# A change to a kernel

A Trainium2 kernel in raw Bass. Each change is traced through the code before it is run; then its result is given, and at the end why.

## The inputs

The reference program's inputs, by name, type and shape:

~~~text
x: float32 [16, 64, 256]
ctx_1024: float32 [16, 1601, 256]
L0_xattn_Wq: float32 [256, 1024]
L0_xattn_Wk: float32 [256, 1024]
L0_xattn_Wv: float32 [256, 1024]
L0_xattn_Wo: float32 [1024, 256]
L0_attn_qkv_w: float32 [768, 256]
L0_attn_qkv_b: float32 [768]
L0_attn_out_w: float32 [256, 256]
L0_attn_out_b: float32 [256]
L0_ffn_gate_w: float32 [8, 256]
L0_ffn_gate_bias: float32 [8]
L0_ffn_w1: float32 [8, 256, 256]
L0_ffn_w3: float32 [8, 256, 256]
L0_ffn_w2: float32 [8, 256, 256]
L0_ffn_sw1: float32 [512, 256]
L0_ffn_sw3: float32 [512, 256]
L0_ffn_sw2: float32 [256, 512]
~~~

## The kernel

This version passes the check below. Parts that the changes do not touch are left out, as marked.

~~~python
from contextlib import ExitStack
import numpy as np
import concourse.bass as bass
from concourse import mybir
ALU = mybir.AluOpType
ACT = mybir.ActivationFunctionType
AX = mybir.AxisListType
F32 = mybir.dt.float32
F32R = mybir.dt.float32r
P = 128
NB, T, D, S = 16, 64, 256, 1601
H, DH = 16, 64
KT = D // P
TOK = NB * T
NT = TOK // P
NU = 2 * NB
NC = -(-S // P)
CW = [P] * (NC - 1) + [S - (NC - 1) * P]
SP = 1602
HQ = 8 * T
LAG = 3
NP_, NH_ = 4, 4
BANK = [0, 1, 2] * 4 + [1]
BANK_AGO = [4, 2, 4] + [3] * 9 + [2]
PIECES = [(0, 384), (384, 384), (768, 384), (1152, SP - 1152)]
PV_GROUPS = [(0, 3), (3, 3), (6, 3), (9, 3), (12, 1)]
SCALE = DH ** -0.5
EPS = 1e-5
H2, DH2 = 16, 16
SCALE2 = DH2 ** -0.5
NE, NSH, INTER = 8, 2, 256
NX = NE + NSH
BIG = 1e30
def cross_attention(nc, x, ctxT, ctx, Wq, WkT, Wv, Wo, ident_d, ident, x1, stats, mv, lnt):
    with ExitStack() as stack:
        def sb(name, shape, dt=F32):
            return stack.enter_context(nc.sbuf_tensor(name, shape, dt))
        def sem(name):
            return stack.enter_context(nc.semaphore(name))
        sT = sb("sT", [P, NC, HQ])
        pex = sb("pex", [P, NP_, HQ])
        pT_hi = sb("pT_hi", [P, NH_, HQ], F32R)
        pT_lo = sb("pT_lo", [P, NH_, HQ], F32R)
        ctx_raw = sb("ctx_raw", [P, 7, D])
        ctx_hi = sb("ctx_hi", [P, NC, D], F32R)
        ctx_lo = sb("ctx_lo", [P, NC, D], F32R)
        ctxT_raw = sb("ctxT_raw", [P, KT, PIECES[2][1] + PIECES[3][1]])
        ctxT_hi = sb("ctxT_hi", [P, KT, SP], F32R)
# ... lines 49 to 59 left out
        cmax = sb("cmax", [P, 4])
        acc = sb("acc", [P, HQ])
        rinv = sb("rinv", [P, 4 * T])
        pcT = sb("pcT", [P, KT, HQ])
        attT = sb("attT", [P, H // 2, 2, T])
        ones = sb("ones", [P, T])
        ps_s = stack.enter_context(nc.psum_tensor("ps_s", [P, 3, 512], F32))
        ps_o = stack.enter_context(nc.psum_tensor("ps_o", [P, KT, 512], F32))
        ps_c = stack.enter_context(nc.psum_tensor("ps_m", [P, 512], F32))
        ps_x = stack.enter_context(nc.psum_tensor("ps_x", [P, 512], F32))
        ps_y = stack.enter_context(nc.psum_tensor("ps_y", [P, 512], F32))
        x_in = [sem("x_first_in"), sem("x_rest_in")]
        wq_in = [sem(f"wq_in{h}") for h in range(2)]
        wk_in = [sem(f"wk_in{h}") for h in range(2)]
        ident_in = sem("ident_in")
        wvo_in = sem("wvo_in")
        ctxT_in = [sem(f"ctxT_in{j}") for j in range(4)]
        ctx_in = [sem(f"ctx_in{g}") for g in range(5)]
        pad_set = sem("pad_set")
        ln_chain = sem("ln_chain")
        ln_var = sem("ln_var")
        ln_root = sem("ln_root")
        xn_ready = sem("xn_ready")
        xt_ps = sem("xt_ps")
        xT_ready = sem("xT_ready")
        q_ps = sem("q_ps")
        qx_ready = sem("qx_ready")
        qy_ready = sem("qy_ready")
        qk_ps = sem("qk_ps")
        qk_hi_ready = sem("qk_hi_ready")
        qk_ready = sem("qk_ready")
        ctxT_hi_ready = sem("ctxT_hi_ready")
        ctxT_ready = sem("ctxT_ready")
        ctx_hi_ready = sem("ctx_hi_ready")
        ctx_ready = sem("ctx_ready")
        s_ps = sem("s_ps")
        s_ready = sem("s_ready")
        max_done = sem("max_done")
        maxT_ps = sem("maxT_ps")
        cmax_ready = sem("cmax_ready")
        cmax_ps = sem("cmax_ps")
        sub_done = sem("sub_done")
        exp_done = sem("exp_done")
        hi_done = sem("hi_done")
        lo_done = sem("lo_done")
        acc_done = sem("acc_done")
        sum_ps = sem("sum_ps")
        rinv_ready = sem("rinv_ready")
        pv_done = sem("pv_done")
        pc0_ready = sem("pc0_ready")
        pc1_ready = sem("pc1_ready")
        att_ps = sem("att_ps")
        att_ready = sem("att_ready")
        out_ps = sem("out_ps")
        out_ready = sem("out_ready")
        x1_stats_ready = sem("x1_stats_ready")
        def wait(eng, s, count):
            if not isinstance(count, int) or count > 0:
                eng.wait_ge(s, count)
        def over_slots(eng, slot):
            for u0 in range(2):
                for c in range(NC):
                    slot(0, u0, c)
            with eng.Fori(0, NU // 8 - 1) as i:
                for u0 in range(2, 10):
                    for c in range(NC):
                        slot(i * 2, u0, c)
            for u0 in range(NU - 6, NU + 2):
                for c in range(NC):
                    slot(0, u0, c)
        def scored(u0):
            return u0 < NU
        def weighed(u0):
            return 1 <= u0 <= NU
        def finished(u0):
            return u0 >= 2
        def next_q(u0):
            return u0 % 4 == 2 and u0 < NU - 2
        def next_qk(u0):
            return u0 % 4 in (0, 3) and u0 < NU - 1
        def qk_half(u0):
            return u0 % 4 != 3
        def has_out(u0):
            return u0 >= 5 and u0 % 4 == 1
        def keys(c):
            return slice(P * c, P * c + CW[c])
        def ctxT_place(j):
            return ctxT_raw[:, :, 384 * (j % 2):384 * (j % 2) + PIECES[j][1]]
        def ctx_place(g):
            c, n = PV_GROUPS[g]
            k = 6 if g == 4 else 3 * (g % 2)
            return ctx_raw[0:CW[c], k:k + n, :]
        def even_odd(a):
            return a[:, 0:4 * T], a[:, 4 * T:8 * T]
# ... lines 154 to 156 left out
        def _(sp):
            ctxT_v = ctxT.rearrange("b (t p) s -> b p t s", p=P)
            ctx_v = ctx[:, 0:(NC - 1) * P, :].rearrange("b (c p) d -> b p c d", p=P)
            def load_ctxT(b, j):
                k, w = PIECES[j][0], min(PIECES[j][1], S - PIECES[j][0])
                sp.dma_start(ctxT_place(j)[:, :, 0:w],
                             ctxT_v[bass.ds(b, 1), :, :, k:k + w].rearrange("b p t s -> p (b t) s")
                             ).then_inc(ctxT_in[j], 16)
            def load_ctx(b, g):
                c, n = PV_GROUPS[g]
                if c < NC - 1:
                    sp.dma_start(ctx_place(g), ctx_v[bass.ds(b, 1), :, c:c + n, :].rearrange("b p c d -> p (b c) d")
                                 ).then_inc(ctx_in[g], 16)
                else:
                    sp.dma_start(ctx_place(g), ctx[bass.ds(b, 1), P * c:S, :].rearrange("b p d -> p b d")
                                 ).then_inc(ctx_in[g], 16)
# ... lines 173 to 176 left out
            def load_wq(h):
                sp.dma_start(wq[:, :, 512 * h:512 * h + 512], Wq_v[:, :, 512 * h:512 * h + 512]).then_inc(wq_in[h], 16)
            def load_wkT(h):
                sp.dma_start(wkT[:, 4 * h:4 * h + 4, :], WkT_v[:, 4 * h:4 * h + 4, :]).then_inc(wk_in[h], 16)
# ... lines 181 to 186 left out
            sp.dma_start(x1[:, 1:NT, :], x_tiles[:, 1:NT, :]).then_inc(x_in[1], 16)
            for j in range(2, 4):
                sp.wait_ge(ctxT_ready, j - 1)
                load_ctxT(0, j)
            for g in (0, 1, 4):
                load_ctx(0, g)
            sp.dma_start(wv[:], Wv.rearrange("(t p) n -> p t n", p=P)).then_inc(wvo_in, 16)
            sp.dma_start(wo[:], Wo.rearrange("(t p) n -> p t n", p=P)).then_inc(wvo_in, 16)
            for g in range(2, 4):
                sp.wait_ge(ctx_ready, g - 1)
                load_ctx(0, g)
            with sp.Fori(0, NB - 1) as b:
                for j in range(4):
                    sp.wait_ge(ctxT_ready, b * 4 + (j + 3))
                    load_ctxT(b + 1, j)
                for g in (0, 1, 4, 2, 3):
                    sp.wait_ge(ctx_ready, b * 5 + {0: 3, 1: 4, 4: 5, 2: 6, 3: 7}[g])
                    load_ctx(b + 1, g)
        @block.gpsimd
        def _(pool):
            pool.memset(ctxT_place(3)[:, :, S - SP:], 0.0).then_inc(pad_set, 1)
            pool.memset(ones[:], 1.0).then_inc(pad_set, 1)
            def split_ctxT(b, j):
                k, w = PIECES[j]
                pool.wait_ge(ctxT_hi_ready, b * 4 + j + 1)
                pool.tensor_tensor(ctxT_lo[:, :, k:k + w], ctxT_place(j),
                                   ctxT_hi[:, :, k:k + w].bitcast(F32), ALU.subtract).then_inc(ctxT_ready, 1)
            def split_ctx(b, g):
                c, n = PV_GROUPS[g]
                w = CW[c]
                pool.wait_ge(ctx_hi_ready, b * 5 + g + 1)
                pool.tensor_tensor(ctx_lo[0:w, c:c + n, :], ctx_place(g),
                                   ctx_hi[0:w, c:c + n, :].bitcast(F32), ALU.subtract).then_inc(ctx_ready, 1)
            for j in range(4):
                split_ctxT(0, j)
            def slot(i, u0, c):
                if u0 % 2 == 0 and 2 <= u0 < NU and c == 0:
                    split_ctxT(i * 2 + u0 // 2, 3)
                if u0 % 2 == 0 and u0 < NU and c in (6, 9, 12):
                    split_ctx(i * 2 + u0 // 2, c // 3 - 2)
                if u0 % 2 == 1 and u0 < NU and c in (2, 4):
                    split_ctx(i * 2 + u0 // 2, c // 2 + 2)
                if u0 % 2 == 1 and u0 < NU - 1 and c in (3, 6, 9):
                    split_ctxT(i * 2 + (u0 + 1) // 2, c // 3 - 1)
                if weighed(u0):
                    w = CW[c]
                    m0, m = NC * (u0 - 1) + c, i * (4 * NC) + (NC * (u0 - 1) + c)
                    pool.wait_ge(hi_done, m + 1)
                    pool.tensor_tensor(pT_lo[0:w, m0 % NH_, :], pex[0:w, m0 % NP_, :],
                                       pT_hi[0:w, m0 % NH_, :].bitcast(F32), ALU.subtract).then_inc(lo_done, 1)
            over_slots(pool, slot)
        @block.scalar
        def _(act):
            def roots(k, tiles):
                act.wait_ge(ln_var, k + 1)
                act.activation(lnt[:, 1, tiles], lnt[:, 0, tiles], ACT.Sqrt).then_inc(ln_root, 1)
            def split_ctxT(b, j):
                k, w = PIECES[j]
                act.wait_ge(ctxT_in[j], b * 16 + 16)
                act.activation(ctxT_hi[:, :, k:k + w], ctxT_place(j), ACT.Copy).then_inc(ctxT_hi_ready, 1)
            def split_ctx(b, g):
                c, n = PV_GROUPS[g]
                w = CW[c]
                act.wait_ge(ctx_in[g], b * 16 + 16)
                act.activation(ctx_hi[0:w, c:c + n, :], ctx_place(g), ACT.Copy).then_inc(ctx_hi_ready, 1)
            def take_xT(k):
                act.wait_ge(xt_ps, k + 1)
                act.activation(xT[:].rearrange("p t q -> p (t q)"), ps_x[:, 0:KT * P], ACT.Copy).then_inc(xT_ready, 1)
            def take_q(k, ps):
                act.wait_ge(q_ps, k * 2 + 2)
                act.activation(qT[:, 4:8, :].rearrange("p m q -> p (m q)"), ps[:], ACT.Copy).then_inc(qy_ready, 1)
            def take_qk(k, g, t, pss):
                act.wait_ge(qk_ps, k * 4 + (2 * g + t + 1))
                for o, ps in enumerate(pss):
                    act.activation(qk_hi[:, g, t, :, 4 * T * o:4 * T * o + 4 * T],
                                   ps[:].rearrange("p (b q) -> p b q", b=2), ACT.Copy, scale=SCALE
                                   ).then_inc(qk_hi_ready, 1)
            roots(0, slice(0, 1))
# ... lines 265 to 273 left out
            def slot(i, u0, c):
                n, n0, w = i * (4 * NC) + (NC * u0 + c), NC * u0 + c, CW[c]
                m, m0 = i * (4 * NC) + (NC * (u0 - 1) + c), NC * (u0 - 1) + c
                if next_qk(u0) and c in (8, 11):
                    take_qk(i + (u0 + 1) // 4, qk_half(u0), c // 11, (ps_x, ps_y))
                if finished(u0) and c == 2:
                    act.wait_ge(pv_done, i * (4 * NC) + NC * (u0 - 1))
                    act.activation(pcT[:, 0, :], ps_o[:, 0, :], ACT.Copy).then_inc(pc0_ready, 1)
                if scored(u0):
                    if c == 0:
                        act.wait_ge(s_ps, n + 1)
                    else:
                        act.wait_ge(max_done, i * 48 + (12 * u0 + c))
                    if weighed(u0):
                        act.wait_ge(sub_done, m + 1)
                    act.activation(sT[0:w, c, :], ps_s[0:w, BANK[c], :], ACT.Copy).then_inc(s_ready, 1)
                if weighed(u0):
                    act.wait_ge(sub_done, m + 1)
                    act.activation(pex[0:w, m0 % NP_, :], pex[0:w, m0 % NP_, :], ACT.Exp).then_inc(exp_done, 1)
                    act.wait_ge(exp_done, m + 1)
                    wait(act, pv_done, m + 1 - NH_)
                    act.activation(pT_hi[0:w, m0 % NH_, :], pex[0:w, m0 % NP_, :], ACT.Copy).then_inc(hi_done, 1)
                if u0 % 2 == 0 and 2 <= u0 < NU and c == 0:
                    act.wait_ge(s_ps, n)
                    split_ctxT(i * 2 + u0 // 2, 3)
                if u0 % 2 == 0 and u0 < NU and c in (6, 9, 12):
                    g = c // 3 - 2
                    wait(act, pv_done, i * (4 * NC) + (NC * (u0 - 1) + sum(PV_GROUPS[g])))
                    split_ctx(i * 2 + u0 // 2, g)
                if u0 % 2 == 1 and u0 < NU and c in (2, 4):
                    g = c // 2 + 2
                    wait(act, pv_done, i * (4 * NC) + (NC * (u0 - 2) + sum(PV_GROUPS[g])))
                    split_ctx(i * 2 + u0 // 2, g)
                if u0 % 2 == 1 and u0 < NU - 1 and c in (3, 6, 9):
                    act.wait_ge(s_ps, n)
                    split_ctxT(i * 2 + (u0 + 1) // 2, c // 3 - 1)
                if next_q(u0) and c == 6:
                    take_xT(i + (u0 + 2) // 4)
                if next_q(u0) and c == 8:
                    take_q(i + (u0 + 2) // 4, ps_y)
                if u0 == 0 and c == 1:
                    roots(1, slice(1, NT))
                if u0 == NU + 1 and c == 1:
                    roots(2, slice(0, NT - 1))
            over_slots(act, slot)
        @block.vector
        def _(dve):
            chain = [0]
            def link(ins):
                chain[0] += 1
                ins.then_inc(ln_chain, 1)
                dve.wait_ge(ln_chain, chain[0])
            def variances(k, tiles):
                dve.wait_ge(x_in[k], 16)
                for n in tiles:
                    last = dve.bn_stats(stats[:, n, :], x1[:, n, :])
                link(last)
                means(tiles)
            def means(tiles):
                cols = slice(tiles[0], tiles[-1] + 1)
                for n in tiles:
                    last = dve.bn_aggr(mv[:, n, :], stats[:, n, :])
                link(last)
                dve.tensor_scalar(lnt[:, 0, cols], mv[:, cols, 1], EPS, None, ALU.add).then_inc(ln_var, 1)
            def inverse_roots(k, tiles):
                cols = slice(tiles[0], tiles[-1] + 1)
                dve.wait_ge(ln_var, k + 1)
                dve.wait_ge(ln_root, k + 1)
                link(dve.reciprocal(lnt[:, 2, cols], lnt[:, 1, cols]))
                link(dve.tensor_tensor(lnt[:, 3, cols], lnt[:, 0, cols], lnt[:, 2, cols], ALU.mult))
                link(dve.tensor_tensor(lnt[:, 4, cols], lnt[:, 3, cols], lnt[:, 1, cols], ALU.add))
                link(dve.tensor_scalar(lnt[:, 5, cols], lnt[:, 4, cols], 0.5, None, ALU.mult))
                link(dve.reciprocal(lnt[:, 2, cols], lnt[:, 5, cols]))
            def normalise(k):
                at = slice(0, 1) if isinstance(k, int) and k == 0 else bass.ds(k, 1)
                dve.tensor_scalar(xn[:].unsqueeze(1), x1[:, at, :], mv[:, at, 0:1].rearrange("p n o -> p (n o)"),
                                  lnt[:, 2, at], ALU.subtract, ALU.mult).then_inc(xn_ready, 1)
            def take_q(k):
                dve.wait_ge(q_ps, k * 2 + 1)
                dve.tensor_copy(qT[:, 0:4, :].rearrange("p m q -> p (m q)"), ps_x[:]).then_inc(qx_ready, 1)
            def take_qk(k, g, t, pss):
                for o, ps in enumerate(pss):
                    dve.wait_ge(qk_hi_ready, k * 8 + (4 * g + 2 * t + o + 1))
                    at = slice(4 * T * o, 4 * T * o + 4 * T)
                    dve.scalar_tensor_tensor(qk_lo[:, g, t, :, at], ps[:].rearrange("p (b q) -> p b q", b=2), SCALE,
                                             qk_hi[:, g, t, :, at].bitcast(F32), ALU.mult, ALU.subtract
                                             ).then_inc(qk_ready, 1)
            variances(0, range(1))
            inverse_roots(0, range(1))
            normalise(0)
            take_q(0)
            take_qk(0, 0, 0, (ps_x, ps_y))
            take_qk(0, 0, 1, (ps_o[:, 0, :], ps_o[:, 1, :]))
            def slot(i, u0, c):
                n, n0, w = i * (4 * NC) + (NC * u0 + c), NC * u0 + c, CW[c]
                m, m0 = i * (4 * NC) + (NC * (u0 - 1) + c), NC * (u0 - 1) + c
                def accumulate(v0, k):
                    wk, at, at0 = CW[k], i * (4 * NC) + (NC * v0 + k), NC * v0 + k
                    dve.wait_ge(exp_done, at + 1)
                    p = pex[0:wk, at0 % NP_, :]
                    if k == 1:
                        wait(dve, sum_ps, i * 4 + v0)
                        q = pex[0:wk, (at0 - 1) % NP_, :]
                    else:
                        dve.wait_ge(acc_done, i * 48 + (12 * v0 + k - 1))
                        q = acc[0:wk, :]
                    dve.tensor_tensor(acc[0:wk, :], q, p, ALU.add).then_inc(acc_done, 1)
                if next_qk(u0) and c in (8, 11):
                    take_qk(i + (u0 + 1) // 4, qk_half(u0), c // 11, (ps_x, ps_y))
                if c == 0 and weighed(u0):
                    dve.wait_ge(maxT_ps, i * 4 + u0)
                    dve.tensor_reduce(cmax[:], ps_c[:].rearrange("p (j q) -> p j q", j=4), AX.X, ALU.max
                                      ).then_inc(cmax_ready, 1)
                if c < 2 and finished(u0):
                    accumulate(u0 - 2, NC - 2 + c)
                if u0 == NU + 1 and c == 1:
                    dve.wait_ge(x1_stats_ready, NT - 1)
                    means(range(NT - 1))
                    inverse_roots(2, range(NT - 1))
                if finished(u0) and c == 2:
                    dve.wait_ge(pv_done, i * (4 * NC) + NC * (u0 - 1))
                    dve.tensor_copy(pcT[:, 1, :], ps_o[:, 1, :]).then_inc(pc1_ready, 1)
                if weighed(u0):
                    if c == 0:
                        dve.wait_ge(cmax_ps, i * 4 + u0)
                    dve.wait_ge(s_ready, m + 1)
                    wait(dve, lo_done, m + 1 - NP_)
                    if c >= NP_:
                        dve.wait_ge(acc_done, i * 48 + (12 * (u0 - 1) + max(c - NP_, 1)))
                    elif finished(u0):
                        dve.wait_ge(acc_done, i * 48 + (12 * (u0 - 2) + (NC - NP_ + c)))
                    dve.tensor_tensor(pex[0:w, m0 % NP_, :], sT[0:w, c, :], ps_c[0:w, :], ALU.subtract
                                      ).then_inc(sub_done, 1)
                if scored(u0) and c >= 1:
                    dve.wait_ge(s_ps, n + 1)
                    if c == 1:
                        dve.wait_ge(s_ready, n)
                        wait(dve, maxT_ps, i * 4 + u0)
                        before = sT[0:w, 0, :]
                    else:
                        dve.wait_ge(max_done, i * 48 + (12 * u0 + c - 1))
                        before = smax[0:w, :]
                    dve.tensor_tensor(smax[0:w, :], ps_s[0:w, BANK[c], :], before, ALU.max).then_inc(max_done, 1)
                if weighed(u0) and c >= 3:
                    accumulate(u0 - 1, c - 2)
                if finished(u0) and c == 4:
                    dve.wait_ge(sum_ps, i * 4 + (u0 - 1))
                    wait(dve, att_ready, i * 4 + (u0 - 2))
                    dve.reciprocal(rinv[:], ps_x[:, 0:4 * T]).then_inc(rinv_ready, 1)
                if next_q(u0) and c == 2:
                    normalise(i + (u0 + 2) // 4)
                if finished(u0) and c == 5:
                    dve.wait_ge(att_ps, i * 4 + (u0 - 1))
                    wait(dve, out_ps, i + (u0 - 2) // 4)
                    dve.wait_ge(rinv_ready, i * 4 + (u0 - 1))
                    dve.tensor_tensor(attT[:, 4 * (u0 % 2):4 * (u0 % 2) + 4, (u0 - 2) // 2 % 2, :],
                                      ps_y[:, 0:4 * T].rearrange("p (m q) -> p m q", m=4),
                                      rinv[:].rearrange("p (m q) -> p m q", m=4), ALU.mult).then_inc(att_ready, 1)
                if has_out(u0) and c == 8:
                    tile = bass.ds(i + (u0 - 5) // 4, 1)
                    dve.wait_ge(out_ps, i + (u0 - 1) // 4)
                    dve.tensor_tensor(x1[:, tile, :], ps_y[:, 0:D].unsqueeze(1), x1[:, tile, :], ALU.add
                                      ).then_inc(out_ready, 1)
                    dve.wait_ge(out_ready, i + (u0 - 1) // 4)
                    dve.bn_stats(stats[:, tile, :], x1[:, tile, :]).then_inc(x1_stats_ready, 1)
                if next_q(u0) and c == 8:
                    take_q(i + (u0 + 2) // 4)
                if u0 == 0 and c == 1:
                    variances(1, range(1, NT))
                if u0 == 0 and c == 3:
                    inverse_roots(1, range(1, NT))
            over_slots(dve, slot)
        @block.tensor
        def _(pe):
            def transpose_x(k):
                pe.wait_ge(xn_ready, k + 1)
                for t in range(KT):
                    last = pe.transpose(ps_x[:, P * t:P * t + P], xn[:, P * t:P * t + P], ident[:])
                last.then_inc(xt_ps, 1)
            def make_q(ps, h):
                for m in range(4 * h, 4 * h + 4):
                    for t in range(KT):
                        last = pe.matmul(ps[:, P * (m % 4):P * (m % 4) + P], wq[:, t, P * m:P * m + P], xT[:, t, :],
                                         start=t == 0, stop=t == KT - 1)
                last.then_inc(q_ps, 1)
            def make_qk(g, t, pss):
                for m in range(4):
                    for o, ps in enumerate(pss):
                        half = slice(DH * o, DH * o + DH)
                        last = pe.matmul(ps[:].rearrange("p (b m q) -> p b m q", b=2, m=4)[:, :, m, :],
                                         wkT[half, 4 * g + m, P * t:P * t + P], qT[half, 4 * g + m, :], start=True,
                                         stop=True)
                last.then_inc(qk_ps, 1)
            pe.wait_ge(ident_in, 16)
            transpose_x(0)
            pe.wait_ge(wq_in[0], 16)
            pe.wait_ge(xT_ready, 1)
            make_q(ps_x, 0)
            pe.wait_ge(wk_in[0], 16)
            pe.wait_ge(qx_ready, 1)
            make_qk(0, 0, (ps_x, ps_y))
            make_qk(0, 1, (ps_o[:, 0, :], ps_o[:, 1, :]))
            pe.wait_ge(wq_in[1], 16)
            make_q(ps_c, 1)
            def slot(i, u0, c):
                n, n0 = i * (4 * NC) + (NC * u0 + c), NC * u0 + c
                def scores():
                    if c == 0 and u0 % 4 < 2:
                        pe.wait_ge(qk_ready, i * 8 + (8 * (u0 // 4) + 4 * (u0 % 2) + 4))
                    if u0 % 2 == 0 and c in (0, 3, 6, 9):
                        pe.wait_ge(ctxT_ready, i * 8 + (2 * u0 + c // 3 + 1))
                    wait(pe, s_ready, n + 1 - BANK_AGO[c])
                    w = CW[c]
                    for t in range(KT):
                        parts = [(ctxT_hi, qk_hi), (ctxT_lo, qk_hi), (ctxT_hi, qk_lo)]
                        for k, (a, b) in enumerate(parts):
                            last = pe.matmul(ps_s[0:w, BANK[c], :], a[:, t, keys(c)], b[:, u0 % 2, t, u0 // 2 % 2, :],
                                             start=t == 0 and k == 0, stop=t == KT - 1 and k == 2)
                    last.then_inc(s_ps, 1)
                def weigh(v0, k):
                    at, at0, w = i * (4 * NC) + (NC * v0 + k), NC * v0 + k, CW[k]
                    if v0 % 2 == 0 and (k % 3 == 0):
                        pe.wait_ge(ctx_ready, i * 10 + (5 * (v0 // 2) + k // 3 + 1))
                    pe.wait_ge(lo_done, at + 1)
                    for t in range(KT):
                        if k == 0:
                            wait(pe, (pc0_ready, pc1_ready)[t], i * 4 + v0)
                        parts = [(ctx_hi, pT_hi), (ctx_lo, pT_hi), (ctx_hi, pT_lo)]
                        for o, (a, b) in enumerate(parts):
                            last = pe.matmul(ps_o[:, t, :], a[0:w, k, P * t:P * t + P], b[0:w, at0 % NH_, :],
                                             start=k == 0 and o == 0, stop=k == NC - 1 and o == 2)
                    last.then_inc(pv_done, 1)
                if scored(u0):
                    scores()
                if weighed(u0) and c == 0:
                    v0 = u0 - 1
                    pe.wait_ge(max_done, i * 48 + (12 * v0 + 12))
                    wait(pe, sub_done, i * (4 * NC) + NC * v0)
                    for j in range(4):
                        last = pe.transpose(ps_c[:, P * j:P * j + P], smax[:, P * j:P * j + P], ident[:])
                    last.then_inc(maxT_ps, 1)
                if finished(u0) and c < LAG - 1:
                    weigh(u0 - 2, NC - LAG + c)
                if finished(u0) and c == 1:
                    weigh(u0 - 2, NC - 1)
                if weighed(u0) and c == 0:
                    pe.wait_ge(cmax_ready, i * 4 + u0)
                    for j in range(4):
                        last = pe.transpose(ps_c[:, P * j:P * j + P], cmax[:, j:j + 1].to_broadcast([P, P]), ident[:])
                    last.then_inc(cmax_ps, 1)
                if finished(u0) and c == 3:
                    pe.wait_ge(acc_done, i * 48 + (12 * (u0 - 2) + 12))
                    for o, cols in enumerate(even_odd(acc)):
                        last = pe.matmul(ps_x[T * o:T * o + T, 0:4 * T], ones[:], cols, start=True, stop=True)
                    last.then_inc(sum_ps, 1)
                if finished(u0) and c == 3:
                    if u0 == 2:
                        pe.wait_ge(wvo_in, 32)
# ... lines 532 to 540 left out
                    last.then_inc(att_ps, 1)
                if weighed(u0) and c >= LAG:
                    weigh(u0 - 1, c - LAG)
                if next_q(u0) and c == 5:
                    pe.wait_ge(rinv_ready, i * 4 + (u0 - 1))
                    transpose_x(i + (u0 + 2) // 4)
                if finished(u0) and c == 7:
                    pe.wait_ge(att_ready, i * 4 + (u0 - 1))
                if has_out(u0) and c == 7:
# ... lines 550 to 557 left out
                if next_qk(u0) and c in (7, 10):
                    k = u0 // 4 + u0 % 4 // 3
                    if c == 10:
                        pe.wait_ge(qk_ready, i * 8 + (8 * k + 4 * qk_half(u0) + 2))
                    elif u0 % 4 == 3:
                        pe.wait_ge(qx_ready, i + (k + 1))
                        pe.wait_ge(qy_ready, i + (k + 1))
                    if c == 7 and finished(u0):
                        pe.wait_ge(rinv_ready, i * 4 + (u0 - 1))
                    elif c == 7:
                        pe.wait_ge(qk_ready, 2)
                        pe.wait_ge(qy_ready, 1)
# ... lines 570 to 572 left out
def self_attention_and_experts(nc, x1, stats, mv, lnt, alibi_d, WqkT, bqk, WV, bV, WoT, bo, gateT, gate_bias,
                               experts, ident, rank_d, diag_d, out):
    with ExitStack() as stack:
        def sb(name, shape, dt=F32):
            return stack.enter_context(nc.sbuf_tensor(name, shape, dt))
        def sem(name):
            return stack.enter_context(nc.semaphore(name))
# ... lines 580 to 616 left out
        ps_a = stack.enter_context(nc.psum_tensor("ps_a", [P, 4, 512], F32))
        ps_b = stack.enter_context(nc.psum_tensor("ps_b", [P, 2, 512], F32))
        ps_c = stack.enter_context(nc.psum_tensor("ps_c", [P, 2, 512], F32))
# ... lines 620 to 671 left out
        ones_set = sem("ones_set")
        def wait(eng, s, count):
            if not isinstance(count, int) or count > 0:
                eng.wait_ge(s, count)
        block = stack.enter_context(nc.Block())
        def ps_qk(n):
            return ps_a[:, n, :] if n < 4 else ps_c[:, n % 2, :]
        def kd_copy(o, j, h):
            return kd[:, o, j, 512 * h:512 * h + 512]
# ... lines 681 to 708 left out
        @block.gpsimd
        def _(pool):
            pool.memset(gates[:, :, NE:NX], 1.0).then_inc(ones_set, 1)
            pool.wait_ge(xn_ready, NT // 2)
            pool.memset(vd[:], 0.0).then_inc(zeros_set, 1)
            pool.wait_ge(bout_in, 16)
            for n in range(NT):
                pool.tensor_tensor(x1b[:, n, :], x1[:, n, :], bout[:], ALU.add).then_inc(x1b_ready, 1)
            def normalise(i):
                pool.wait_ge(pinv_ready, i + 1)
                pool.tensor_tensor(pr[:, i % 3], pr[:, i % 3], pinv[:, i % 3, :].unsqueeze(2).to_broadcast([P, 16, T]),
                                   ALU.mult).then_inc(p_ready, 1)
            def expert_weights(i, e):
                pool.wait_ge(ewh_ready, i * 2 + (e + 1))
                pool.tensor_tensor(w_lo[:, e % 2], w_raw[:, e % 2], w_hi[:, e % 2].bitcast(F32), ALU.subtract
                                   ).then_inc(ew_ready, 1)
            def split_xnT(m):
                t, cols = m % 2, slice(512 * (m // 2), 512 * (m // 2) + 512)
                pool.wait_ge(xnT_hi_ready, m + 1)
                pool.tensor_tensor(xnT_lo[:, t, cols], xnT[:, t, cols], xnT_hi[:, t, cols].bitcast(F32),
                                   ALU.subtract).then_inc(xnT_lo_ready, 1)
            def shift(i):
                pool.wait_ge(pmax_ready, i + 1)
                pool.tensor_tensor(pr[:, i % 3], pr[:, i % 3], pmax[:, i % 3, :].unsqueeze(2).to_broadcast([P, 16, T]),
                                   ALU.subtract).then_inc(shifted, 1)
            expert_weights(0, 0)
            shift(0)
# ... lines 736 to 742 left out
            expert_weights(0, 1)
            with pool.Fori(1, NX // 2) as i:
                for e in range(2):
                    expert_weights(i, e)
        @block.scalar
        def _(act):
            def roots(n, cols):
                act.wait_ge(var_ready, n + 1)
                act.activation(lnt[:, 1, cols], lnt[:, 0, cols], ACT.Sqrt).then_inc(root_ready, 1)
            roots(0, slice(NT - 1, NT))
            def take_xnT(h, ps):
                act.wait_ge(xnT_ps, 2 * h + 2)
                act.activation(xnT[:, 1, 512 * h:512 * h + 512], ps, ACT.Copy).then_inc(xnT_act_ready, 1)
            def take_q(h, o):
                act.wait_ge(qk_ps, 4 * h + o + 1)
                act.activation(qT[:, o, 512 * h:512 * h + 512], ps_qk(4 * h + o), ACT.Identity, bias=bqk_s[:, o:o + 1]
                               ).then_inc(qT_ready, 1)
            def take_k(h, o):
                act.wait_ge(qk_ps, 4 * h + 2 + o + 1)
                for j in range(4):
                    act.activation(kd_copy(o, j, h), ps_qk(4 * h + 2 + o), ACT.Identity, bias=kbias[:, o, j:j + 1],
                                   scale=diag[:, j:j + 1]).then_inc(kd_act_ready, 1)
            def values(n):
                act.wait_ge(v_ps, n + 1)
                for o in range(2):
                    half = slice(T * o, T * o + T)
                    act.activation(vd[half, 4 * n:4 * n + 4, :, DH2 * o:DH2 * o + DH2].rearrange("p b x c -> p (b x) c"),
                                   ps_b[half, n % 2, :].rearrange("p (x c) -> p x c", c=DH2), ACT.Copy
                                   ).then_inc(vd_ready, 1)
# ... lines 772 to 778 left out
            def split_xnT(m):
                t, cols = m % 2, slice(512 * (m // 2), 512 * (m // 2) + 512)
                act.wait_ge(xnT_ready, 2 + m + 1)
                act.activation(xnT_hi[:, t, cols], xnT[:, t, cols], ACT.Copy).then_inc(xnT_hi_ready, 1)
            def split_weights(i, e):
                act.wait_ge(ew_in[e % 2], i * 16 + 16 * (e // 2 + 1))
                wait(act, ey_ps, i * 16 + 8 * (e - 1))
                act.activation(w_hi[:, e % 2], w_raw[:, e % 2], ACT.Copy).then_inc(ewh_ready, 1)
            def exp(i):
                act.wait_ge(shifted, i + 1)
                act.activation(pr[:, i % 3], pr[:, i % 3], ACT.Exp).then_inc(p_exp, 1)
            def take_oT(i):
                act.wait_ge(o_ps, i + 1)
                for t in range(KT):
                    act.activation(oT[:, i % 2, t, :], ps_c[:, i % 2, P * t:P * t + P], ACT.Identity,
                                   bias=bv[:, t:t + 1]).then_inc(oT_ready, 1)
            def take_prT(i):
                for w in range(2):
                    act.wait_ge(prT_ps, 2 * i + w + 1)
                    act.activation(prT[:, i % 2, 4 * w:4 * w + 4, :].rearrange("p m q -> p (m q)"), ps_b[:, w, :],
                                   ACT.Copy).then_inc(prT_ready, 1)
# ... lines 800 to 822 left out
            def silu(i, e, h, m):
                act.wait_ge(ab2_ps, i * 8 + (4 * e + 2 * h + m + 1))
                act.activation(act_a[:, m, :], ps_a[:, 2 * m, :], ACT.Silu).then_inc(silu_ready, 1)
            def split_hidden(i, e, h, m):
                act.wait_ge(hid_ready, i * 8 + (4 * e + 2 * h + m + 1))
                act.activation(hid_hi[:, h, m, :], hid[:, m, :], ACT.Copy).then_inc(hid_hi_ready, 1)
            def hidden(i, e, h):
                wait(act, ey_ps, i * 16 + (8 * (e - 1) + 4 * h + 4))
                for m in range(KT):
                    silu(i, e, h, m)
                    split_hidden(i, e, h, m)
            def two_experts(i, last):
                for e in range(2):
                    if isinstance(i, int) and i == 0 and e == 0:
# ... lines 837 to 843 left out
                        act.activation(gt[:, 1], gt[:, 0], ACT.Exp).then_inc(gl_exp, 1)
                    else:
                        hidden(i, e, 0)
                    if not (last and e == 1):
# ... lines 848 to 854 left out
        def _(dve):
            chain = [0]
            def link(ins):
                chain[0] += 1
                ins.then_inc(chain_s, 1)
                dve.wait_ge(chain_s, chain[0])
            def variances(tiles):
                for n in tiles:
                    last = dve.bn_aggr(mv[:, n, :], stats[:, n, :])
                link(last)
                cols = slice(tiles[0], tiles[-1] + 1)
                dve.tensor_scalar(lnt[:, 0, cols], mv[:, cols, 1], EPS, None, ALU.add).then_inc(var_ready, 1)
            def inverse_roots(k, tiles):
                cols = slice(tiles[0], tiles[-1] + 1)
                dve.wait_ge(var_ready, k + 1)
                dve.wait_ge(root_ready, k + 1)
                link(dve.reciprocal(lnt[:, 2, cols], lnt[:, 1, cols]))
                link(dve.tensor_tensor(lnt[:, 3, cols], lnt[:, 0, cols], lnt[:, 2, cols], ALU.mult))
                link(dve.tensor_tensor(lnt[:, 4, cols], lnt[:, 3, cols], lnt[:, 1, cols], ALU.add))
                link(dve.tensor_scalar(lnt[:, 5, cols], lnt[:, 4, cols], 0.5, None, ALU.mult))
                link(dve.reciprocal(lnt[:, 2, cols], lnt[:, 5, cols]))
            def normalise(rows, tiles):
                for n in tiles:
                    dve.tensor_scalar(xn[:, n, :], rows[:, n, :], mv[:, n, 0:1], lnt[:, 2, n:n + 1],
                                      ALU.subtract, ALU.mult).then_inc(xn_ready, 1)
            def take_xnT(k, h, ps):
                for t in range(KT):
                    dve.wait_ge(xnT_ps, 4 * k + 2 * h + t + 1)
                    dve.tensor_copy(xnT[:, t, 512 * h:512 * h + 512], ps[:, t, :]).then_inc(xnT_ready, 1)
            def take_xnT0(h, ps):
                dve.wait_ge(xnT_ps, 2 * h + 1)
                dve.tensor_copy(xnT[:, 0, 512 * h:512 * h + 512], ps).then_inc(xnT_ready, 1)
# ... lines 887 to 895 left out
            def take_k(h, o):
                dve.wait_ge(kbias_ready, 1)
                dve.wait_ge(qk_ps, 4 * h + 2 + o + 1)
                for j in range(4):
                    dve.tensor_scalar(kd_copy(o, j, h), ps_qk(4 * h + 2 + o), diag[:, j:j + 1], kbias[:, o, j:j + 1], ALU.mult,
                                      ALU.add).then_inc(kd_dve_ready, 1)
            def scores(i):
                s = pr[:, i % 3]
                dve.wait_ge(sc_ps, i + 1)
                if i == 0:
                    dve.wait_ge(wv_in, 64)
                if i >= 3:
                    dve.wait_ge(prT_ps, 2 * (i - 2))
                dve.scalar_tensor_tensor(s.rearrange("p h k -> p (h k)"),
                                         ps_a[:, 2 * (i % 2):2 * (i % 2) + 2, :].rearrange("p w c -> p (w c)"),
                                         SCALE2, alibi[:], ALU.mult, ALU.add).then_inc(sc_ready, 1)
                dve.wait_ge(sc_ready, i + 1)
                dve.tensor_reduce(pmax[:, i % 3, :], s, AX.X, ALU.max).then_inc(pmax_ready, 1)
            def sums(i):
                dve.wait_ge(p_exp, i + 1)
                dve.tensor_reduce(psum_r[:, i % 3, :], pr[:, i % 3], AX.X, ALU.add).then_inc(psum_ready, 1)
                dve.wait_ge(psum_ready, i + 1)
                dve.reciprocal(pinv[:, i % 3, :], psum_r[:, i % 3, :]).then_inc(pinv_ready, 1)
            def residual(i):
                dve.wait_ge(x1b_ready, i + 1)
                dve.wait_ge(y_ps, i + 1)
                dve.tensor_tensor(x2[:, i, :], ps_c[:, i % 2, D:2 * D], x1b[:, i, :], ALU.add).then_inc(x2_ready, 1)
                dve.wait_ge(x2_ready, i + 1)
                dve.bn_stats(stats[:, i, :], x2[:, i, :]).then_inc(x2_stats_ready, 1)
# ... lines 925 to 948 left out
            def hidden_unit(i, e, h, m):
                unit = i * 8 + (4 * e + 2 * h + m)
                dve.wait_ge(silu_ready, unit + 1)
                dve.tensor_tensor(hid[:, m, :], act_a[:, m, :], ps_a[:, 2 * m + 1, :], ALU.mult
                                  ).then_inc(hid_ready, 1)
                dve.wait_ge(hid_hi_ready, unit + 1)
                dve.tensor_tensor(hid_lo[:, h, m, :], hid[:, m, :], hid_hi[:, h, m, :].bitcast(F32),
                                  ALU.subtract).then_inc(hid_lo_ready, 1)
            hidden_unit(0, 0, 0, 0)
            take_xnT(1, 1, ps_b)
            hidden_unit(0, 0, 0, 1)
            def over_e(a):
                return a.unsqueeze(2).to_broadcast([P, NT, NE])
            def over_n(a):
                return a.unsqueeze(1).to_broadcast([P, NT, NE])
            dve.wait_ge(gl_ps, 1)
            logits = ps_c[:, 0, 0:NT * NE].rearrange("p (n e) -> p n e", n=NT)
            link(dve.tensor_reduce(gr[:, 0, :], logits, AX.X, ALU.max))
            dve.tensor_tensor(gt[:, 0], logits, over_e(gr[:, 0, :]), ALU.subtract).then_inc(gl_shifted, 1)
            dve.wait_ge(gl_exp, 1)
            link(dve.tensor_reduce(gr[:, 1, :], gt[:, 1], AX.X, ALU.add))
            link(dve.reciprocal(gr[:, 2, :], gr[:, 1, :]))
            link(dve.tensor_tensor(gt[:, 2], gt[:, 1], over_e(gr[:, 2, :]), ALU.mult))
            dve.wait_ge(wrest_in, 64)
            link(dve.tensor_tensor(gt[:, 3], gt[:, 2], over_n(gb[:]), ALU.add))
            for k in range(2):
                biased, chosen = gt[:, 3], gt[:, 6 + k]
# ... lines 976 to 980 left out
                if k == 0:
                    link(dve.scalar_tensor_tensor(biased, chosen, -BIG, biased, ALU.mult, ALU.add))
            link(dve.tensor_tensor(gt[:, 4], gt[:, 6], gt[:, 7], ALU.add))
            link(dve.tensor_tensor(gates[:, :, 0:NE], gt[:, 4], gt[:, 2], ALU.mult))
            def hidden(i, e, h):
                for m in range(KT):
                    hidden_unit(i, e, h, m)
            def accumulate(i, e, h):
                for n in range(4):
                    tile = 4 * h + n
                    dve.wait_ge(ey_ps, i * 16 + (8 * e + tile + 1))
                    wait(dve, acc_ready, i * 16 + (8 * e + tile + 1 - NT))
                    y = (ps_b, ps_c)[n // 2][:, n % 2, 0:D]
                    g = gates[:, tile, bass.ds(i * 2 + e, 1)]
                    dve.scalar_tensor_tensor(x2[:, tile, :], y, g, x2[:, tile, :], ALU.mult, ALU.add
                                             ).then_inc(acc_ready, 1)
            dve.wait_ge(ones_set, 1)
            hidden(0, 0, 1)
            accumulate(0, 0, 0)
            hidden(0, 1, 0)
            accumulate(0, 0, 1)
            hidden(0, 1, 1)
            accumulate(0, 1, 0)
            with dve.Fori(1, NX // 2) as i:
                hidden(i, 0, 0)
                accumulate(i - 1, 1, 1)
                hidden(i, 0, 1)
                accumulate(i, 0, 0)
                hidden(i, 1, 0)
                accumulate(i, 0, 1)
                hidden(i, 1, 1)
                accumulate(i, 1, 0)
            accumulate(NX // 2 - 1, 1, 1)
        @block.tensor
        def _(pe):
            def transpose_xn(k, h, ps):
                for t in range(KT):
                    for n in range(4):
                        pe.wait_ge(xn_ready, NT * k + 4 * h + n + 1)
                        last = pe.transpose(ps[:, t, P * n:P * n + P], xn[:, 4 * h + n, P * t:P * t + P], ident[:])
                    last.then_inc(xnT_ps, 1)
            transpose_xn(0, 0, ps_a[:, 0:2])
            def make_qk(n):
                for t in range(KT):
                    last = pe.matmul(ps_qk(n), wqk[:, t, P * (n % 4):P * (n % 4) + P],
                                     xnT[:, t, 512 * (n // 4):512 * (n // 4) + 512], start=t == 0, stop=t == KT - 1)
                last.then_inc(qk_ps, 1)
# ... lines 1028 to 1033 left out
            def make_v(n):
                if n >= 2:
                    pe.wait_ge(vd_ready, 2 * (n - 1))
                for b in range(4 * n, 4 * n + 4):
                    for o in range(2):
                        for t in range(KT):
                            last = pe.matmul(ps_b[T * o:T * o + T, n % 2, P * (b % 4):P * (b % 4) + P],
                                             xnT[:, t, T * b:T * b + T], wvs[:, t, P * o:P * o + P],
                                             start=t == 0, stop=t == KT - 1)
                last.then_inc(v_ps, 1)
            def scores(i):
                if i < 2:
                    pe.wait_ge(qT_ready, 2)
                    pe.wait_ge(kd_act_ready, 4)
                    pe.wait_ge(kd_dve_ready, 4)
                else:
                    pe.wait_ge(sc_ready, i - 1)
                if i == NT // 2:
# ... lines 1052 to 1062 left out
            def transpose_probs(i):
                pe.wait_ge(p_ready, i + 1)
                if i >= 1:
                    pe.wait_ge(prT_ready, 2 * i)
                else:
                    pe.wait_ge(vd_ready, 8)
                for w in range(2):
                    for m in range(4):
                        h = 8 * w + 2 * m
                        last = pe.transpose(ps_b[:, w, P * m:P * m + P],
                                            pr[:, i % 3, h:h + 2, :].rearrange("p h k -> p (h k)"), ident[:])
                    last.then_inc(prT_ps, 1)
            def multiply_v(i):
                pe.wait_ge(vd_ready, 2 * (i // 2) + 2)
                if i >= 2:
                    pe.wait_ge(x2_ready, i - 1)
                elif i == 0:
                    pe.wait_ge(kd_act_ready, 8)
                    pe.wait_ge(kd_dve_ready, 8)
# ... lines 1082 to 1089 left out
            def project(i):
                pe.wait_ge(oT_ready, 2 * i + 2)
                for t in range(KT):
                    last = pe.matmul(ps_c[:, i % 2, D:2 * D], oT[:, i % 2, t, :], woT[:, t, :], start=t == 0,
                                     stop=t == KT - 1)
                last.then_inc(y_ps, 1)
# ... lines 1096 to 1122 left out
            def router(tiles):
                for n in tiles:
                    for t in range(KT):
                        last = pe.matmul(ps_c[:, 0, NE * n:NE * n + NE], xnT[:, t, P * n:P * n + P], gw[:, t, :],
                                         start=t == 0, stop=t == KT - 1)
                return last
            def hidden(i, e, h):
                if h == 0:
                    pe.wait_ge(ew_ready, i * 2 + (e + 1))
                for m in range(KT):
                    unit = i * 8 + (4 * e + 2 * h + m)
                    wait(pe, hid_ready, unit - 1)
                    for k in range(2):
                        for t in range(KT):
# ... lines 1137 to 1142 left out
            def outputs(i, e, h):
                unit = i * 8 + (4 * e + 2 * h)
                pe.wait_ge(hid_lo_ready, unit + 2)
                for n in range(4):
                    tile = 4 * h + n
                    wait(pe, acc_ready, i * 16 + (8 * e + tile + 1 - 4))
                    for t in range(KT):
                        parts = [(hid_hi, w_hi), (hid_lo, w_hi), (hid_hi, w_lo)]
# ... lines 1151 to 1180 left out
def program(nc, x, ctxT, ctx, Wq, WkT, Wv, Wo, alibi, WqkT, bqk, WV, bV, WoT, bo, gateT, gate_bias,
            experts, ident, rank, diag, out):
    with ExitStack() as stack:
        x1 = stack.enter_context(nc.sbuf_tensor("x1", [P, NT, D], F32))
        ident_s = stack.enter_context(nc.sbuf_tensor("ident", [P, P], F32))
        stats = stack.enter_context(nc.sbuf_tensor("stats", [P, NT, 6], F32))
        mv = stack.enter_context(nc.sbuf_tensor("mv", [P, NT, 2], F32))
        lnt = stack.enter_context(nc.sbuf_tensor("lnt", [P, 6, NT], F32))
        cross_attention(nc, x, ctxT, ctx, Wq, WkT, Wv, Wo, ident, ident_s, x1, stats, mv, lnt)
        self_attention_and_experts(nc, x1, stats, mv, lnt, alibi, WqkT, bqk, WV, bV, WoT, bo, gateT, gate_bias,
                                   experts, ident_s, rank, diag, out)
def layouts(v):
    qkv = v["L0_attn_qkv_w"].reshape(H2, 3 * DH2, D)
    qkv_b = v["L0_attn_qkv_b"].reshape(H2, 3 * DH2)
    def even_odd(a):
        return a.reshape(2, 4, 2, *a.shape[1:]).transpose(2, 0, 1, *range(3, a.ndim + 2))
# ... lines 1197 to 1200 left out
    return {
# ... lines 1202 to 1225 left out
        "diag": np.tile(np.repeat(np.eye(4, dtype=np.float32), DH2, axis=0), (2, 1)),
    }
def kernel(**inputs):
# ... lines 1229 to 1234 left out
    for name, a in layouts({k: _np.asarray(v) for k, v in inputs.items()}).items():
        a = _np.ascontiguousarray(a)
        arrays[f"in_{name}_dram"] = a
        args[name] = nc.dram_tensor(f"in_{name}_dram", a.shape, _mybir.dt.from_np(a.dtype), kind="ExternalInput").ap()
    out = nc.dram_tensor("out_0_dram", (TOK, D), _mybir.dt.float32, kind="ExternalOutput").ap()
# ... lines 1240 to 1243 left out
~~~

## The check

Each version is built for the chip and then run in the instruction-level simulator with its race detector on. The run must end, and the outputs must be finite and agree with the reference within bounds. A version can fail by a data race, a semaphore race, a deadlock, NaN or inf, wrong values, a read of memory that it has not written, or a refusal by the build. The simulator fills memory that was never written with NaN and refuses most reads of bytes that still belong to an earlier tile.

## Change 1, to the kernel above

~~~diff
--- before.py
+++ after.py
@@ -102,6 +102,7 @@
         exp_done = sem("exp_done")
         hi_done = sem("hi_done")
         lo_done = sem("lo_done")
+        lo_last = sem("lo_last")
         acc_done = sem("acc_done")
         sum_ps = sem("sum_ps")
         rinv_ready = sem("rinv_ready")
@@ -217,6 +218,16 @@
                 pool.wait_ge(ctx_hi_ready, b * 5 + g + 1)
                 pool.tensor_tensor(ctx_lo[0:w, c:c + n, :], ctx_place(g),
                                    ctx_hi[0:w, c:c + n, :].bitcast(F32), ALU.subtract).then_inc(ctx_ready, 1)
+            def accumulate(k):
+                at, w = NC * (NU - 1) + k, CW[k]
+                pool.wait_ge(exp_done, at + 1)
+                if k == 1:
+                    pool.wait_ge(sum_ps, NU - 1)
+                    q = pex[0:w, (at - 1) % NP_, :]
+                else:
+                    pool.wait_ge(acc_done, 12 * (NU - 1) + k - 1)
+                    q = acc[0:w, :]
+                pool.tensor_tensor(acc[0:w, :], q, pex[0:w, at % NP_, :], ALU.add).then_inc(acc_done, 1)
             for j in range(4):
                 split_ctxT(0, j)
             def slot(i, u0, c):
@@ -228,7 +239,11 @@
                     split_ctx(i * 2 + u0 // 2, c // 2 + 2)
                 if u0 % 2 == 1 and u0 < NU - 1 and c in (3, 6, 9):
                     split_ctxT(i * 2 + (u0 + 1) // 2, c // 3 - 1)
-                if weighed(u0):
+                if u0 == NU and c >= 3:
+                    accumulate(c - 2)
+                if u0 == NU + 1 and c < 2:
+                    accumulate(NC - 2 + c)
+                if weighed(u0) and u0 < NU:
                     w = CW[c]
                     m0, m = NC * (u0 - 1) + c, i * (4 * NC) + (NC * (u0 - 1) + c)
                     pool.wait_ge(hi_done, m + 1)
@@ -384,8 +399,15 @@
                     dve.wait_ge(maxT_ps, i * 4 + u0)
                     dve.tensor_reduce(cmax[:], ps_c[:].rearrange("p (j q) -> p j q", j=4), AX.X, ALU.max
                                       ).then_inc(cmax_ready, 1)
-                if c < 2 and finished(u0):
+                def low_half(k):
+                    at, wk = NC * (NU - 1) + k, CW[k]
+                    dve.wait_ge(hi_done, at + 1)
+                    dve.tensor_tensor(pT_lo[0:wk, at % NH_, :], pex[0:wk, at % NP_, :],
+                                      pT_hi[0:wk, at % NH_, :].bitcast(F32), ALU.subtract).then_inc(lo_last, 1)
+                if c < 2 and finished(u0) and u0 <= NU:
                     accumulate(u0 - 2, NC - 2 + c)
+                if u0 == NU + 1 and c == 0:
+                    low_half(NC - 1)
                 if u0 == NU + 1 and c == 1:
                     dve.wait_ge(x1_stats_ready, NT - 1)
                     means(range(NT - 1))
@@ -397,7 +419,10 @@
                     if c == 0:
                         dve.wait_ge(cmax_ps, i * 4 + u0)
                     dve.wait_ge(s_ready, m + 1)
-                    wait(dve, lo_done, m + 1 - NP_)
+                    if u0 == NU and c >= NP_:
+                        dve.wait_ge(lo_last, c + 1 - NP_)
+                    else:
+                        wait(dve, lo_done, m + 1 - NP_)
                     if c >= NP_:
                         dve.wait_ge(acc_done, i * 48 + (12 * (u0 - 1) + max(c - NP_, 1)))
                     elif finished(u0):
@@ -414,7 +439,9 @@
                         dve.wait_ge(max_done, i * 48 + (12 * u0 + c - 1))
                         before = smax[0:w, :]
                     dve.tensor_tensor(smax[0:w, :], ps_s[0:w, BANK[c], :], before, ALU.max).then_inc(max_done, 1)
-                if weighed(u0) and c >= 3:
+                if u0 == NU and c >= 1:
+                    low_half(c - 1)
+                elif weighed(u0) and c >= 3:
                     accumulate(u0 - 1, c - 2)
                 if finished(u0) and c == 4:
                     dve.wait_ge(sum_ps, i * 4 + (u0 - 1))
@@ -494,7 +521,10 @@
                     at, at0, w = i * (4 * NC) + (NC * v0 + k), NC * v0 + k, CW[k]
                     if v0 % 2 == 0 and (k % 3 == 0):
                         pe.wait_ge(ctx_ready, i * 10 + (5 * (v0 // 2) + k // 3 + 1))
-                    pe.wait_ge(lo_done, at + 1)
+                    if v0 < NU - 1:
+                        pe.wait_ge(lo_done, at + 1)
+                    else:
+                        pe.wait_ge(lo_last, k + 1)
                     for t in range(KT):
                         if k == 0:
                             wait(pe, (pc0_ready, pc1_ready)[t], i * 4 + v0)
~~~

### Trace

1. Hunks in order.
- Hunk 1 adds semaphore `lo_last`.
- Hunk 2 adds `accumulate(k)` on GpSimd. It reads `pex` and `acc`, writes `acc`, waits `exp_done`, `sum_ps` and `acc_done`, and increments `acc_done`.
- Hunk 3 makes GpSimd call it at u0 = 32 for c ≥ 3 and at u0 = 33 for c < 2, and limits its low-half work to u0 < 32.
- Hunk 4 adds `low_half(k)` on Vector (reads `pex` and `pT_hi`, writes `pT_lo`, increments `lo_last`). It confines the Vector accumulate at c < 2 to u0 ≤ 32 and calls `low_half(12)` at u0 = 33, c = 0.
- Hunk 5 makes the `pex` reuse wait use `lo_last` at u0 = 32, c ≥ 4.
- Hunk 6 calls `low_half(c - 1)` on Vector at u0 = 32, c ≥ 1, instead of `accumulate`.
- Hunk 7 makes PE `weigh` wait on `lo_last` for v0 = 31.

2. Which slots are literal? NU = 32, NC = 13. `over_slots` runs u0 = 0, 1, then a loop with u0 = 2..9 and `slot(i * 2, ...)`, three trips covering units 2 to 25, then u0 = 26..33 with i = 0. Inside the loop u0 is at most 9, so `u0 == NU` is false there and v0 is at most 8 in `weigh`. Tail values need no i term. `at = NC * (NU - 1) + k` is 403 + k, matching m at u0 = 32.

3. `lo_done` now ends at 31 × 13 = 403, its last increment at u0 = 31, c = 12. Does anything wait for more? Vector at u0 = 32, c = 0..3 waits m + 1 - 4 = 400..403. PE waits on it only for v0 < 31, at most 402 + 1 = 403. Neither exceeds 403.

4. `lo_last` counts. Vector issues `low_half(0)` at c = 1 up to `low_half(11)` at c = 12, then `low_half(12)` at u0 = 33, c = 0: 13 increments. PE waits k + 1 = 1..13. The subtraction at c = 4 waits 1 (low half 0, issued at c = 1); at c = 12 it waits 9 (low half 8, issued at c = 9). Each is earlier in Vector's own program. No wait there is ahead of its increment.

5. `pT_lo` overwrite. `low_half(0)` writes slot 403 % 4 = 3, last written by GpSimd for 399 and read by PE. Is that read finished? `dve.wait_ge(hi_done, at + 1)` waits 404; ScalarE issued that copy after `wait(act, pv_done, m + 1 - NH_)`, 400, which is `weigh(30, 9)` complete. That PE group had itself waited for GpSimd's write by `lo_done` 400. For k = 12 the chain is `hi_done` 416, then `pv_done` 412, `weigh(31, 8)`. Both the earlier write and the earlier read are ordered.

6. `low_half` operands: the inputs are `pex` and `pT_hi` bitcast to F32, and `hi_done` covers both the exponent result and the high half. The output is an SBUF F32R tile, as `qk_lo` already is for a Vector instruction. Both SBUF inputs start at partition 0, so the Trainium skill's different-quadrant hang (VectorE page) does not arise. The last chunk has 65 rows on all operands. Legal.

7. `pex` reuse in unit 31. Subtraction c overwrites the slot of chunk c - 4. Its readers include the low half (`lo_last` ≥ c - 3) and the sum (`acc_done` ≥ 372 + max(c - 4, 1)). At c = 4, 373 is the GpSimd k = 1 add, which reads chunks 0 and 1. At c = 5, 373 covers chunk 1; at c = 12, 380 covers chunk 8. For c = 0..3, the count 360 + 9 + c, 369..372, covers unit 30's Vector adds. Every reader is covered by a wait, directly or through another one.

8. Which engine supplies `acc_done`, and can their increments mix? Vector's unit 30 adds are k = 1..10 at u0 = 31, c = 3..12, and k = 11, 12 at u0 = 32, c = 0, 1, allowed by `u0 <= NU`. That totals 31 × 12 = 372. GpSimd adds k = 1..10 at u0 = 32, c = 3..12, and k = 11, 12 at u0 = 33, totalling 384. GpSimd's first add follows `pool.wait_ge(sum_ps, NU - 1)`, 31. PE makes the 31st `sum_ps` increment at u0 = 32, c = 3 after `acc_done` 372. So all Vector increments precede every GpSimd increment, and each later GpSimd add waits 372 + k - 1. Vector's waits of at most 372 cannot be met early by GpSimd increments.

9. `acc` contents. The same `sum_ps` wait orders PE's read of unit 30's `acc`, and through it Vector's writes, before GpSimd overwrites it. The k = 1 add starts afresh from two `pex` chunks, with `exp_done` 405 covering both. Chained adds have their own completion wait, so the skill's warning that consecutive Pool instructions are no barrier between cores is met. PE at u0 = 33, c = 3 waits 384. All operands are SBUF, so GpSimd touches no PSUM.

10. Could the new order close a cycle? `low_half(c - 1)` needs high half c - 1, hence `pv_done` 399 + c.
- c = 1: 400, PE at u0 = 31, c = 12.
- c = 2: 401, PE c = 0, whose printed needs are `max_done`, `sub_done` 403 and `lo_done` 401, all earlier.
- c = 4: 403, PE c = 1. Its subtraction first needs GpSimd k = 1, hence `sum_ps` 31 at PE c = 3, which needs `acc_done` 372 from Vector c = 1.
- c = 5: 404, `weigh(31, 0)` in PE c = 3, needing `lo_last` 1 and `pc0_ready`, `pc1_ready` 31 from slot 2.
PE's attention matmuls in slot 3 are partly left out. The reciprocal is in Vector slot 4 and the multiply into `attT` follows `low_half(4)` in slot 5. The multiply itself needs `att_ps`, so the printed lines give no reverse need.

11. Later slots. `low_half(8)` at c = 9 needs `weigh(31, 4)` at PE c = 7. PE slot 7 waits `att_ready` 31, produced in Vector slot 5. At c = 12, `low_half(11)` needs `pv_done` 411, PE c = 10. The lag remains two slots.

12. The end. Vector u0 = 33, c = 0 issues `low_half(12)`, needing PE c = 11 of the prior unit. PE u0 = 33 weighs 10, then 11 and 12 at c = 1, needing `lo_last` 13. Vector reaches its `pv_done` 416 wait only at c = 2, after that increment. At c = 1 its `x1_stats_ready` 7 comes from u0 = 29, and ScalarE's root needs only `ln_var`. GpSimd's last adds need `exp_done` 415 and 416, independent of this tail. No cycle appears.

13. Branch coverage: at u0 = 32 the `elif` skips Vector's accumulate for c ≥ 3, and u0 = 33 is excluded by `u0 <= NU`. No sum is done twice or dropped. The arithmetic and its order are unchanged, only the engines differ.

14. Weighing: no fault was found. The riskiest access is GpSimd's first write of `acc` with `acc_done` passing between engines; `pool.wait_ge(sum_ps, NU - 1)` closes it. The small residue is the hidden part of PE slot 3. The forecast is a pass.

Verdict before the run: it passes the check (chance of passing: 90 in 100).

### Result

The version passed the check. It also gave the right result on a Trainium2 chip.

## Why change 1 passed

A near version failed with a semaphore race:

~~~text
SemaphoreRace: DVE (I-6320) increments semaphore 143:lo_done from 403 to 404 and is not ordered after PE (I-10462)'s wait for it >= 402, which can be met by Pool (I-1011) (incremented it to 402) and also by this update: on hardware the wait may pass after either.
~~~

From that version to this one:

~~~diff
--- before.py
+++ after.py
@@ -103,4 +103,5 @@
         hi_done = sem("hi_done")
         lo_done = sem("lo_done")
+        lo_last = sem("lo_last")
         acc_done = sem("acc_done")
         sum_ps = sem("sum_ps")
@@ -403,5 +404,5 @@
                     dve.wait_ge(hi_done, at + 1)
                     dve.tensor_tensor(pT_lo[0:wk, at % NH_, :], pex[0:wk, at % NP_, :],
-                                      pT_hi[0:wk, at % NH_, :].bitcast(F32), ALU.subtract).then_inc(lo_done, 1)
+                                      pT_hi[0:wk, at % NH_, :].bitcast(F32), ALU.subtract).then_inc(lo_last, 1)
                 if c < 2 and finished(u0) and u0 <= NU:
                     accumulate(u0 - 2, NC - 2 + c)
@@ -419,5 +420,8 @@
                         dve.wait_ge(cmax_ps, i * 4 + u0)
                     dve.wait_ge(s_ready, m + 1)
-                    wait(dve, lo_done, m + 1 - NP_)
+                    if u0 == NU and c >= NP_:
+                        dve.wait_ge(lo_last, c + 1 - NP_)
+                    else:
+                        wait(dve, lo_done, m + 1 - NP_)
                     if c >= NP_:
                         dve.wait_ge(acc_done, i * 48 + (12 * (u0 - 1) + max(c - NP_, 1)))
@@ -518,5 +522,8 @@
                     if v0 % 2 == 0 and (k % 3 == 0):
                         pe.wait_ge(ctx_ready, i * 10 + (5 * (v0 // 2) + k // 3 + 1))
-                    pe.wait_ge(lo_done, at + 1)
+                    if v0 < NU - 1:
+                        pe.wait_ge(lo_done, at + 1)
+                    else:
+                        pe.wait_ge(lo_last, k + 1)
                     for t in range(KT):
                         if k == 0:
~~~

The deciding rule comes from the message: an increment that a wait does not count but that could also meet it must be ordered after that wait or after the increments that the wait counts.

In the near version Vector's `low_half(0)` raised `lo_done`. Its printed waits bring `hi_done` to 404 and, through `wait(dve, lo_done, m + 1 - NP_)` in slot c = 1, `lo_done` to 401. Nothing holds it behind Pool's 402nd and 403rd increments or PE's waits for them in `weigh(30, 11)` and `weigh(30, 12)`. The reported run counted 403 to 404. By the code, on another schedule (not run), Vector's increment could supply 402 before Pool wrote that `pT_lo` chunk, so PE could read old data.

Here `.then_inc(lo_last, 1)` gives Vector its own counter. Pool alone raises `lo_done` to 403. Unit 31's readers use `pe.wait_ge(lo_last, k + 1)` and `dve.wait_ge(lo_last, c + 1 - NP_)`.

`acc_done` still has two producers, but `pool.wait_ge(sum_ps, NU - 1)` keeps it sound. The 31st `sum_ps` follows PE's wait for 372, so every Vector increment has landed before Pool adds 373, and the old `acc` has been read. The chip result agrees for this version; the near version on a chip is not run.

The trace in hindsight. The forecast was right. Steps 3, 4 and 8 decided it: `lo_done` ends at 403, `lo_last` runs 1 to 13, and `acc_done` changes producer only after 372. The counts `pv_done` 400 for `low_half(0)` and `x1_stats_ready` 7 at u0 = 29 hold. The trace checked shared producers only for `acc_done`; it never stated why `low_half` could not raise `lo_done`, the near version's fault. Steps 10 and 14 left a doubt on PE's partly omitted slot 3; the passing run settles that no deadlock arises there.

To carry over. When the last part of a producer's work moves to another engine, check whether waits on the old count can still be pending when the new engine increments it; use a separate semaphore, or show a wait that orders the handover after all earlier increments or after those waits.
